# A change to a kernel

A Trainium2 kernel in Tile for eight cores. Each change is traced through the code before it is run; then its result is given, and at the end why.

## The inputs

From the reference program:

~~~python
kernel_name = 'mk_conv_attn_hybrid_d2_conv_nhwc384_r4_77bb5d'
~~~

The reference program's inputs, by name, type and shape, before any split over the cores:

~~~text
x: bfloat16 [8, 32, 32, 96]
L0_conv_Wg: bfloat16 [96, 8]
L0_conv_bg: bfloat16 [8]
L0_conv_W1: bfloat16 [8, 96, 384]
L0_conv_b1: bfloat16 [8, 384]
L0_conv_W2: bfloat16 [8, 384, 96]
L0_conv_b2: bfloat16 [8, 96]
L1_attn_w_attn: bfloat16 [288, 96]
L1_attn_b_attn: bfloat16 [288]
L1_attn_w_proj: bfloat16 [96, 96]
L1_attn_b_proj: bfloat16 [96]
L1_ffn_gate_w: bfloat16 [96, 4]
L1_ffn_gate_b: bfloat16 [4]
L1_ffn_w1: bfloat16 [4, 96, 384]
L1_ffn_b1: bfloat16 [4, 384]
L1_ffn_w2: bfloat16 [4, 384, 96]
L1_ffn_b2: bfloat16 [4, 96]
~~~

## The kernel

This version passes the check below.

~~~python
from contextlib import ExitStack
from concourse import bass, mybir
from concourse.masks import make_identity
from concourse.libnrt import PhysicalAddress, get_dma_mask_from_physical, logical_to_physical_core_id
BF = mybir.dt.bfloat16
F32 = mybir.dt.float32
ACTF = mybir.ActivationFunctionType
ALU = mybir.AluOpType
AX = mybir.AxisListType.X
ENG = mybir.EngineType
def input_shard_spec():
    return {"x": (("core_a", "core_b", "hbm"), None, None, None)}
def kernel(tc, ins, outs):
    nc = tc.nc
    out = outs[0]
    P = 128
    D = 96
    HID = 384
    C = 8
    NE0 = 8
    NE1 = 4
    H = 6
    ins = {k: v[tuple(slice(None) for _ in v.shape)] for k, v in ins.items()}
    out = out[tuple(slice(None) for _ in out.shape)]
    with (
        tc.tile_pool(name="w", bufs=1) as wp,
        tc.tile_pool(name="work", bufs=2) as work,
        tc.tile_pool(name="hbuf", bufs=6) as hp,
        tc.tile_pool(name="pbig", bufs=2, space=bass.MemoryType.PSUM) as pbig,
        tc.tile_pool(name="py", bufs=3, space=bass.MemoryType.PSUM) as py,
        tc.tile_pool(name="psm", bufs=1, space=bass.MemoryType.PSUM) as psm,
        tc.manual_schedule(engines={ENG.Activation, ENG.DVE}),
    ):
        def sm(shape, dt=F32, name="sm"):
            return psm.tile(shape, dt, tag="sm", name=name)
        def yb(shape, dt=F32, name="yb"):
            return py.tile(shape, dt, tag="yb", name=name)
        def mm(o, lhsT, rhs, start=True, stop=True, **kw):
            return nc.tensor.matmul(o, lhsT, rhs, start=start, stop=stop, **kw)
        def blockmask(nblk, per, name):
            t = wp.tile([nblk * per, nblk, D], BF, name=name)
            nc.gpsimd.memset(t[:].rearrange("p a b -> p (a b)").bitcast(F32), 1.0019378662109375)
            nc.gpsimd.affine_select(
                out=t[:], in_=t[:], compare_op=ALU.is_ge, fill=0.0, base=0,
                pattern=[[-per, nblk], [0, D]], channel_multiplier=1,
            )
            nc.gpsimd.affine_select(
                out=t[:], in_=t[:], compare_op=ALU.is_ge, fill=0.0, base=per - 1,
                pattern=[[per, nblk], [0, D]], channel_multiplier=-1,
            )
            return t
        def ones_rows(t, eng):
            eng.memset(t[D : t.shape[0], :].bitcast(F32), 1.0019378662109375)
        x_tok = wp.tile([P, C, D], BF, name="x_tok")
        xf = ins["x"].rearrange("b h w d -> (b h w) d")
        for i, eng in enumerate((nc.sync, nc.scalar)):
            eng.dma_start(
                out=x_tok[:, 4 * i : 4 * i + 4, :].rearrange("p (a c) d -> p a c d", a=2),
                in_=xf[512 * i : 512 * i + 512].rearrange("(a p c) d -> p a c d", a=2, c=2),
            )
        w1 = wp.tile([P, NE0, HID], BF, name="w1")
        w1v = ins["L0_conv_W1"].rearrange("e d f -> d e f")
        ones = wp.tile([P, 1], BF, name="ones")
        nc.vector.memset(ones[:], 1.0)
        tbl = wp.tile([P, 1], BF, name="tbl")
        mhalf = wp.tile([P, 8], F32, name="mhalf")
        nc.vector.memset(mhalf[:], -0.5)
        g3 = wp.tile([D, 32, 3], F32, name="g3")
        nc.vector.memset(g3[:], 1.0 / 3072.0)
        nc.vector.memset(w1[D:P].rearrange("p e f -> p (e f)").bitcast(F32), 0.0)
        nc.scalar.dma_start(out=w1[D : D + 1, :, :], in_=ins["L0_conv_b1"].unsqueeze(0))
        wg0 = wp.tile([D + 1, NE0], BF, name="wg0")
        nc.scalar.dma_start(out=wg0[0:D, :], in_=ins["L0_conv_Wg"][:, :])
        nc.sync.dma_start(out=w1[0:D, 0:2, :], in_=w1v[:, 0:2, :])
        nc.scalar.dma_start(out=wg0[D : D + 1, :], in_=ins["L0_conv_bg"].unsqueeze(0))
        nc.scalar.activation(tbl[:], ones[:], ACTF.Gelu)
        w2 = wp.tile([P, NE0, 3, D], BF, name="w2")
        w2v = ins["L0_conv_W2"].rearrange("e (p g) o -> p e g o", g=3)
        nc.scalar.dma_start(out=w2[:, 0:4], in_=w2v[:, 0:4])
        nc.sync.dma_start(out=w1[0:D, 2:8, :], in_=w1v[:, 2:8, :])
        nc.sync.dma_start(out=w2[:, 4:8], in_=w2v[:, 4:8])
        wat = wp.tile([D, 4, D], BF, name="wat")
        nc.sync.dma_start(out=wat[:, 0:3, :], in_=ins["L1_attn_w_attn"].rearrange("(s r) d -> r s d", s=3))
        nc.sync.dma_start(out=wat[:, 3, :], in_=ins["L1_attn_w_proj"][:, :])
        b2r = wp.tile([C * NE0, D], BF, name="b2r")
        nc.sync.dma_start(
            out=b2r[:], in_=ins["L0_conv_b2"].unsqueeze(0).to_broadcast([C, NE0, D])
        )
        waT = wp.tile([D + 1, 4, D], BF, name="waT")
        nc.sync.dma_start(out=waT[D : D + 1, 0:3, :], in_=ins["L1_attn_b_attn"].rearrange("(o s r) -> o s r", o=1, s=3))
        nc.sync.dma_start(out=waT[D : D + 1, 3, :], in_=ins["L1_attn_b_proj"].unsqueeze(0))
        wg1 = wp.tile([D + 1, NE1], BF, name="wg1")
        nc.sync.dma_start(out=wg1[0:D, :], in_=ins["L1_ffn_gate_w"][:, :])
        nc.sync.dma_start(out=wg1[D : D + 1, :], in_=ins["L1_ffn_gate_b"].unsqueeze(0))
        xnT = wp.tile([P, C * P], BF, name="xnT")
        ones_rows(xnT, nc.vector)
        x2T = wp.tile([P, C * P], BF, name="x2T")
        f1 = wp.tile([P, NE1, HID], BF, name="f1")
        nc.vector.memset(f1[D:P].rearrange("p e f -> p (e f)").bitcast(F32), 0.0)
        nc.sync.dma_start(out=f1[0:D, :, :], in_=ins["L1_ffn_w1"].rearrange("e d f -> d e f"))
        nc.sync.dma_start(out=f1[D : D + 1, :, :], in_=ins["L1_ffn_b1"].unsqueeze(0))
        f2 = wp.tile([P, NE1, 3, D], BF, name="f2")
        nc.sync.dma_start(out=f2[:], in_=ins["L1_ffn_w2"].rearrange("e (p g) o -> p e g o", g=3))
        fb2r = wp.tile([4 * NE1, D], BF, name="fb2r")
        nc.sync.dma_start(
            out=fb2r[:], in_=ins["L1_ffn_b2"].unsqueeze(0).to_broadcast([4, NE1, D])
        )
        ones_rows(x2T, nc.vector)
        ident = wp.tile([P, P], BF, name="ident")
        make_identity(nc, ident[:])
        nc.gpsimd.affine_select(
            out=g3[:], in_=g3[:], compare_op=ALU.is_ge, fill=0.0, base=0,
            pattern=[[-3, 32], [0, 3]], channel_multiplier=1,
        )
        nc.gpsimd.affine_select(
            out=g3[:], in_=g3[:], compare_op=ALU.is_ge, fill=0.0, base=2,
            pattern=[[3, 32], [0, 3]], channel_multiplier=-1,
        )
        b2blk = blockmask(C, NE0, "b2blk")
        fb2blk = blockmask(4, NE1, "fb2blk")
        warm = yb([P, 512], F32, "warm")
        for _ in range(5):
            mm(warm[:], ones[:].to_broadcast([P, P]), ones[:].to_broadcast([P, 512]))
        gram = sm([D, D + 1], F32, "gram")
        for i in range(8):
            xc = x_tok[:, i, :]
            mm(gram[:, 0:D], xc, xc, start=(i == 0), stop=(i == 7), skip_group_check=True)
            mm(gram[:, D : D + 1], xc, ones[:], start=False, stop=(i == 7), skip_group_check=True)
        xT_ps = yb([D, C * P], BF, "xT_ps")
        for i in range(8):
            nc.tensor.transpose(xT_ps[:, i * P : (i + 1) * P], x_tok[:, i, :], ident[:])
        junk = work.tile([D, D], F32, name="junk")
        st = work.tile([D, 3], F32, name="st")
        nc.vector.scalar_tensor_tensor(
            out=junk[:], in0=gram[:, 0:D], scalar=1.0, in1=ident[0:D, 0:D],
            op0=ALU.mult, op1=ALU.mult, accum_out=st[:, 1:2],
        )
        nc.vector.tensor_copy(out=st[:, 0:1], in_=gram[:, D : D + 1])
        nc.vector.tensor_scalar(out=st[:, 2:3], in0=gram[:, D : D + 1], scalar1=-1.0, scalar2=None, op0=ALU.mult)
        ones2 = wp.tile([P, 1], BF, name="ones2")
        nc.vector.tensor_copy(out=ones2[0:D], in_=st[:, 0:1])
        nc.vector.memset(ones2[:], 1.0)
        gst_ps = sm([D, 3], F32, "gst_ps")
        mm(gst_ps[:], g3[:].rearrange("p a b -> p (a b)"), st[:])
        for _ in range(4):
            mm(warm[:], ones2[:].to_broadcast([P, P]), ones2[:].to_broadcast([P, 512]))
        gst = work.tile([D, 3], F32, name="gst")
        nc.vector.tensor_copy(out=gst[:], in_=gst_ps[:])
        gvar = work.tile([D, 2], F32, name="gvar")
        nc.vector.scalar_tensor_tensor(
            out=gvar[:, 0:1], in0=gst[:, 0:1], scalar=gst[:, 2:3], in1=gst[:, 1:2],
            op0=ALU.mult, op1=ALU.add,
        )
        nc.vector.tensor_scalar(
            out=gvar[:, 0:1], in0=gvar[:, 0:1], scalar1=0.0, scalar2=1e-5, op0=ALU.max, op1=ALU.add
        )
        nc.gpsimd.tensor_tensor(out=gvar[:, 1:2], in0=gvar[:, 0:1], in1=mhalf[:D, 0:1], op=ALU.pow)
        for hf in range(2):
            hs = slice(hf * 512, hf * 512 + 512)
            nc.vector.tensor_scalar(
                out=xnT[0:D, hs], in0=xT_ps[:, hs], scalar1=gst[:, 2:3], scalar2=gvar[:, 1:2],
                op0=ALU.add, op1=ALU.mult,
            )
        nc.vector.tensor_tensor(
            out=b2blk[:], in0=b2blk[:], in1=b2r[:].unsqueeze(1).to_broadcast([C * NE0, C, D]), op=ALU.mult
        )
        xlT = wp.tile([D + 1, C * P], BF, name="xlT")
        yT = wp.tile([D + 1, C * P], BF, name="yT")
        va = wp.tile([P, C, H, 17], BF, name="va")
        wqk = wp.tile([D + 1, 2, P], BF, name="wqk")
        cbias = wp.tile([P, P], BF, name="cbias")
        kz = wp.tile([P, H, C * P], BF, name="kz")
        hmask = wp.tile([P, H], F32, name="hmask")
        nc.gpsimd.memset(hmask[:], 1.0)
        nc.gpsimd.affine_select(
            out=hmask[:], in_=hmask[:], compare_op=ALU.is_ge, fill=0.0, base=0, pattern=[[-17, H]], channel_multiplier=1,
        )
        nc.gpsimd.affine_select(
            out=hmask[:], in_=hmask[:], compare_op=ALU.is_ge, fill=0.0, base=16, pattern=[[17, H]], channel_multiplier=-1,
        )
        ones_rows(xlT, nc.gpsimd)
        nc.gpsimd.memset(va[:, :, :, 16:17], 1.0)
        nc.gpsimd.memset(wqk[:], 0.0)
        nc.gpsimd.memset(wqk[D : D + 1, 1, 0 : 17 * H].rearrange("p (h d) -> p h d", d=17)[:, :, 0:1], 1.0)
        nc.gpsimd.memset(cbias[:], 0.0)
        nc.gpsimd.affine_select(
            out=cbias[:], in_=cbias[:], compare_op=ALU.is_ge, fill=-1.0e30, base=0,
            pattern=[[1, P]], channel_multiplier=-1,
        )
        nc.gpsimd.memset(kz[:, 0:3].rearrange("p h t -> p (h t)").bitcast(F32), 0.0)
        nc.gpsimd.memset(kz[:, 3:6].rearrange("p h t -> p (h t)").bitcast(F32), 0.0)
        ones_rows(yT, nc.gpsimd)
        lgpad = {}
        for c0, n in ((0, 4), (4, 2), (6, 2)):
            lgpad[c0] = wp.tile([P, n, 8], F32, name="lgpad%d" % c0)
            nc.gpsimd.memset(lgpad[c0][:], -3.0e38)
        acc = wp.tile([P, C, D], F32, name="acc")
        o_sb = wp.tile([P, C, D], BF, name="o_sb")
        gates = {"f": wp.tile([P, C, NE1], F32, name="gf")}
        def top2(lg, nch, E, name):
            m1 = work.tile([P, nch], F32, name=name + "m1")
            nc.vector.tensor_reduce(out=m1[:], in_=lg[:], axis=AX, op=ALU.max)
            l2 = work.tile([P, nch, E], F32, name=name + "l2")
            nc.vector.tensor_tensor(
                out=l2[:], in0=lg[:], in1=m1[:].unsqueeze(2).to_broadcast([P, nch, E]), op=ALU.is_ge
            )
            nc.vector.scalar_tensor_tensor(
                out=l2[:], in0=l2[:], scalar=-3.0e38, in1=lg[:], op0=ALU.mult, op1=ALU.add
            )
            m2 = work.tile([P, nch], F32, name=name + "m2")
            nc.vector.tensor_reduce(out=m2[:], in_=l2[:], axis=AX, op=ALU.max)
            mask = work.tile([P, nch, E], F32, name=name + "mask")
            nc.vector.tensor_tensor(
                out=mask[:], in0=lg[:], in1=m2[:].unsqueeze(2).to_broadcast([P, nch, E]), op=ALU.is_ge
            )
            return m1, m2, mask
        def conv_gates():
            lp = sm([P, C, NE0], F32, "lp")
            for c in range(C):
                mm(lp[:, c, :], xnT[0 : D + 1, c * P : (c + 1) * P], wg0[:])
            lg = work.tile([P, C, NE0], F32, name="clg")
            nc.vector.tensor_copy(out=lg[:], in_=lp[:])
            m1, m2, mask = top2(lg, C, NE0, "c")
            s = work.tile([P, C], F32, name="cs")
            nc.vector.tensor_tensor(out=s[:], in0=m1[:], in1=m2[:], op=ALU.add)
            d = work.tile([P, C, NE0], F32, name="cd")
            nc.vector.scalar_tensor_tensor(
                out=d[:], in0=s[:].unsqueeze(2).to_broadcast([P, C, NE0]), scalar=-0.5, in1=lg[:],
                op0=ALU.mult, op1=ALU.add,
            )
            yield
            t = work.tile([P, C, NE0], F32, name="ct")
            nc.scalar.activation(t[:], d[:], ACTF.Tanh)
            nc.vector.tensor_scalar(out=t[:], in0=t[:], scalar1=0.5, scalar2=0.5, op0=ALU.mult, op1=ALU.add)
            g = work.tile([P, C, NE0], F32, name="cg")
            nc.vector.tensor_tensor(out=g[:], in0=t[:], in1=mask[:], op=ALU.mult)
            gates["c"] = g
        def conv_bias():
            g = gates["c"]
            gb = work.tile([P, C * NE0], BF, name="cgb")
            nc.vector.tensor_copy(out=gb[:], in_=g[:].rearrange("p c e -> p (c e)"))
            gp = sm([C * NE0, P], BF, "gp")
            nc.tensor.transpose(gp[:], gb[:], ident[:])
            gT = work.tile([C * NE0, P], BF, name="cgT")
            nc.vector.tensor_copy(out=gT[:], in_=gp[:])
            gates["bc"] = bc = wp.tile([P, C, D], F32, name="bc")
            for hf in range(2):
                hs = slice(hf * 4, hf * 4 + 4)
                ap = sm([P, 4, D], F32, "ap")
                mm(ap[:], gT[:], b2blk[:, hs, :])
                yield 1
                nc.vector.tensor_tensor(out=bc[:, hs], in0=ap[:], in1=x_tok[:, hs], op=ALU.add)
                if not hf:
                    yield 5
        def wprep():
            wtp = sm([D, 4, D], BF, "wtp")
            for s in range(4):
                nc.tensor.transpose(wtp[:, s, :], wat[:, s, :], ident[:D, :D])
            nc.vector.tensor_tensor(
                out=fb2blk[:], in0=fb2blk[:], in1=fb2r[:].unsqueeze(1).to_broadcast([4 * NE1, 4, D]), op=ALU.mult
            )
            nc.vector.tensor_copy(out=waT[0:D], in_=wtp[:])
            wv = waT[:, 0:2, :].rearrange("p s (h d) -> p s h d", d=16)
            wo = wqk[:, :, 0 : 17 * H].rearrange("p s (h d) -> p s h d", d=17)
            nc.vector.tensor_scalar(
                out=wo[:, 0, :, 1:17], in0=wv[:, 0], scalar1=0.25, scalar2=None, op0=ALU.mult
            )
            nc.vector.tensor_copy(out=wo[:, 1, :, 1:17], in_=wv[:, 1])
            yield 1
        SAFE = (72.0 / (97.0 * 0.25)) ** 4
        def guard():
            hd16 = wp.tile([D, H, 16], BF, name="hd16")
            nc.gpsimd.memset(hd16[:], 1.0)
            nc.gpsimd.affine_select(
                out=hd16[:], in_=hd16[:], compare_op=ALU.is_ge, fill=0.0, base=0,
                pattern=[[-16, H], [0, 16]], channel_multiplier=1,
            )
            nc.gpsimd.affine_select(
                out=hd16[:], in_=hd16[:], compare_op=ALU.is_ge, fill=0.0, base=15,
                pattern=[[16, H], [0, 16]], channel_multiplier=-1,
            )
            hsum = wp.tile([D, H], F32, name="hsum")
            nc.gpsimd.tensor_copy(out=hsum[:], in_=hd16[:, :, 0])
            yield 2
            gq = sm([D, 2, D], F32, "gq")
            for i in range(2):
                mm(gq[:, i, :], waT[:, i, :], waT[:, i, :], start=i == 0, skip_group_check=True)
            gm = work.tile([D, 2, D], BF, name="gm")
            nc.vector.tensor_tensor(
                out=gm[:], in0=gq[:],
                in1=hd16[:].rearrange("p h d -> p (h d)").unsqueeze(1).to_broadcast([D, 2, D]), op=ALU.mult,
            )
            yield 1
            gp = sm([D, 2, D], F32, "gqk")
            for i in range(2):
                mm(gp[:, i, :], gm[:, i, :], gm[:, 1 - i, :], start=i == 0, skip_group_check=True)
            ga = work.tile([D, D], F32, name="ga")
            nc.vector.tensor_copy(out=ga[:], in_=gp[:, 0, :])
            gj = work.tile([D, D], F32, name="gj")
            gr = work.tile([D, 1], F32, name="gr")
            nc.vector.scalar_tensor_tensor(
                out=gj[:], in0=gp[:, 1, :], scalar=1.0, in1=ga[:], op0=ALU.mult, op1=ALU.mult, accum_out=gr[:],
            )
            yield 1
            gh = sm([1, H], F32, "gh")
            mm(gh[:], gr[:], hsum[:])
            ok = work.tile([1, H], F32, name="ok")
            nc.vector.tensor_scalar(out=ok[:], in0=gh[:], scalar1=SAFE, scalar2=None, op0=ALU.is_le)
            yield 1
            bad = work.tile([1, 1], F32, name="bad")
            nc.vector.tensor_reduce(out=bad[:], in_=ok[:], axis=AX, op=ALU.add)
            flag = wp.tile([1, 1], mybir.dt.int32, name="flag")
            nc.vector.tensor_scalar(
                out=flag[:], in0=bad[:], scalar1=-1.0, scalar2=float(H), op0=ALU.mult, op1=ALU.add
            )
            gates["flag"] = nc.values_load(flag[0:1, 0:1], engines=(ENG.PE, ENG.DVE), min_val=0, max_val=H)
        def shift(c0, n):
            hs = slice(c0 * P, (c0 + n) * P)
            rows = 17 * H
            with tc.If(gates["flag"] > 0):
                mx = work.tile([P, n, H, 2], F32, tag="mx", bufs=1, name="mx")
                nc.vector.memset(mx[:], -3.0e38)
                for h in range(H):
                    qz = work.tile([rows, n * P], BF, tag="qz", bufs=2, name="qz")
                    nc.vector.tensor_scalar(
                        out=qz[:], in0=qf[0:rows, hs], scalar1=hmask[0:rows, h : h + 1], scalar2=None, op0=ALU.mult
                    )
                    for c in range(n):
                        q = c0 + c
                        for i, j0 in enumerate(range(0, q + 1, 4)):
                            js = min(4, q + 1 - j0)
                            rp = sm([P, 4 * P], F32, "rp")
                            mm(rp[:, 0 : js * P], qz[:, c * P : (c + 1) * P], kf[:, j0 * P : (j0 + js) * P],
                               stop=j0 + js <= q, skip_group_check=True)
                            if j0 + js > q:
                                mm(rp[:, (js - 1) * P : js * P], cbias[:], ident[:], start=False, skip_group_check=True)
                            nc.vector.tensor_reduce(
                                out=mx[:, c, h, i : i + 1], in_=rp[:, 0 : js * P], axis=AX, op=ALU.max
                            )
                mn = work.tile([P, n, P], BF, tag="mn", bufs=1, name="mn")
                nc.vector.memset(mn[:], 0.0)
                mv = mn[:, :, 0:rows].rearrange("p c (h d) -> p c h d", d=17)[:, :, :, 0]
                nc.vector.tensor_tensor(out=mv, in0=mx[:, :, :, 0], in1=mx[:, :, :, 1], op=ALU.max)
                nc.vector.tensor_scalar(out=mv, in0=mv, scalar1=-1.0, scalar2=None, op0=ALU.mult)
                sp = sm([P, n * P], F32, "sp")
                mm(sp[:], ident[:], qf[:, hs], stop=False, skip_group_check=True)
                for c in range(n):
                    mm(sp[:, c * P : (c + 1) * P], mn[:, c, :], ident[:], start=False, skip_group_check=True)
                nc.vector.tensor_copy(out=qf[:, hs], in_=sp[:])
        def layernorm(s0, n, dst, name, gaps):
            stt = work.tile([P, n, 6], F32, name=name + "st")
            mvv = work.tile([P, n, 2], F32, name=name + "mv")
            for c in range(n):
                nc.vector.bn_stats(out=stt[:, c, :], in_=acc[:, s0 + c, :])
                if c == 1 and n > 2:
                    yield 1
            for c in range(n):
                nc.vector.bn_aggr(out=mvv[:, c, :], in_=stt[:, c, :])
            ve = work.tile([P, n], F32, name=name + "ve")
            nc.vector.tensor_scalar(out=ve[:], in0=mvv[:, :, 1], scalar1=1e-5, scalar2=None, op0=ALU.add)
            rs = work.tile([P, n], F32, name=name + "rs")
            nc.gpsimd.tensor_tensor(out=rs[:], in0=ve[:], in1=mhalf[:, 0:n], op=ALU.pow)
            yield gaps[0]
            if len(gaps) > 3:
                for _ in range(gaps[3]):
                    yield "m"
            xn = work.tile([P, n, D], BF, name=name + "xn")
            for c in range(n):
                nc.vector.tensor_scalar(
                    out=xn[:, c, :], in0=acc[:, s0 + c, :], scalar1=mvv[:, c, 0:1], scalar2=rs[:, c : c + 1],
                    op0=ALU.subtract, op1=ALU.mult,
                )
                if c == 1 and n > 2:
                    yield 1
            yield gaps[1]
            tp = sm([D, n, P], BF, name + "tp")
            for c in range(n):
                nc.tensor.transpose(tp[:, c, :], xn[:, c, :], ident[:])
            nc.vector.tensor_copy(out=dst, in_=tp[:])
            yield gaps[2]
        qf = wp.tile([P, C * P], BF, name="qf")
        kf = wp.tile([17 * H, C * P], BF, name="kf")
        def qkv(c0, n, gaps, nk=0, g=2):
            hs = slice(c0 * P, (c0 + n) * P)
            if gaps is not None:
                yield from layernorm(c0, n, xlT[0:D, hs].rearrange("d (p c) -> d c p", c=n), "l1", gaps)
            kp = sm([P, n * P], F32, "kp")
            mm(kp[:], wqk[:, 1, :], xlT[:, hs])
            nc.vector.tensor_copy(out=kf[:, hs], in_=kp[0 : 17 * H, :])
            for h in range(nk):
                nc.vector.tensor_scalar(
                    out=kz[0 : 17 * H, h, hs], in0=kf[:, hs], scalar1=hmask[0 : 17 * H, h : h + 1], scalar2=None,
                    op0=ALU.mult,
                )
            for h in range(nk, H):
                rs = slice(17 * h, 17 * h + 17)
                nc.sync.dma_start(out=kz[rs, h, hs], in_=kf[rs, hs])
            yield g
            qp = sm([P, n * P], F32, "qp")
            mm(qp[:], wqk[:, 0, :], xlT[:, hs])
            nc.vector.tensor_copy(out=qf[:, hs], in_=qp[:])
            yield g
            shift(c0, n)
            yield g
            vp = sm([P, n, D], F32, "vp")
            for c in range(n):
                cc = c0 + c
                mm(vp[:, c, :], xlT[:, cc * P : (cc + 1) * P], waT[:, 2, :])
            nc.vector.tensor_copy(
                out=va[:, c0 : c0 + n, :, 0:16],
                in_=vp[:].rearrange("p c (h d) -> p c h d", h=H),
            )
            yield 1
        def moe_units(s0, n, E, xT, w1t, w2t, gkey, last):
            ts = slice(s0 * P, (s0 + n) * P)
            w = n * P
            per = 1024 // w
            cur = {}
            def make(t):
                items = [divmod(per * t + i, 3) for i in range(per)]
                def produce():
                    hps = pbig.tile([P, 1024], F32, tag="big", name="hps")
                    for i, (e, f) in enumerate(items):
                        wv = w1t[:, e, :].rearrange("p (q g) -> p g q", g=3)
                        mm(hps[:, i * w : i * w + w], wv[:, f, :], xT[:, ts])
                    h = hp.tile([P, 1024], BF, tag="h", name="h")
                    nc.scalar.activation(h[:], hps[:], ACTF.Gelu)
                    cur[t] = h
                def consume():
                    h = cur.pop(t)
                    g = gates[gkey]
                    for i, (e, f) in enumerate(items):
                        if f == 0:
                            cur["y"] = yb([P, n, D], F32, "y")
                        y = cur["y"]
                        for c in range(n):
                            mm(y[:, c, :], h[:, i * w + c * P : i * w + (c + 1) * P], w2t[:, e, f, :],
                               start=(f == 0 and c == 0), stop=(f == 2), skip_group_check=True)
                        if f < 2:
                            continue
                        an = acc[:, s0 : s0 + n]
                        if e < E - (2 if not last else 4 if s0 > 2 else 1):
                            split = e == E - (2 if last else 3)
                            if split:
                                tmp = work.tile([P, n, D], F32, tag="part", bufs=2, name="part")
                                cur["part"] = tmp
                            else:
                                tmp = work.tile([P, n, D], F32, tag="tmp", bufs=6, name="tmp")
                            nc.vector.tensor_tensor(
                                out=tmp[:], in0=y[:],
                                in1=g[:, s0 : s0 + n, e : e + 1].to_broadcast([P, n, D]), op=ALU.mult,
                            )
                            hook()
                            if split:
                                continue
                            if not last and e == 0:
                                cur["src"] = gates["bc"][:, s0 : s0 + n] if s0 else tmp[:]
                                if not s0:
                                    continue
                            nc.gpsimd.tensor_tensor(out=an, in0=tmp[:], in1=cur.pop("src", an), op=ALU.add)
                            if not last and not s0 and e == 4:
                                nc.gpsimd.tensor_tensor(out=an, in0=an, in1=gates["bc"][:, 0:n], op=ALU.add)
                            continue
                        dst = (o_sb if last and e == E - 1 else acc)[:, s0 : s0 + n]
                        src = an
                        if not last or s0 < 4:
                            src = cur["part"][:]
                            if last or e == E - 2:
                                dst = src
                        for c in range(n):
                            nc.vector.scalar_tensor_tensor(
                                out=dst[:, c, :], in0=y[:, c, :], scalar=g[:, s0 + c, e : e + 1],
                                in1=src[:, c, :], op0=ALU.mult, op1=ALU.add,
                            )
                            hook()
                        if last and s0 < 4:
                            nc.vector.tensor_tensor(out=o_sb[:, s0 : s0 + n], in0=src, in1=an, op=ALU.add)
                            hook()
                        if not last and e == E - 2:
                            nc.vector.tensor_tensor(out=src, in0=src, in1=an, op=ALU.add)
                return produce, consume
            return [make(t) for t in range(E * 3 // per)]
        o_tiles = {}
        last_p = [None]
        def att_units(c0, n, order):
            cur = {"first": True}
            units = []
            banks = []
            for js in order:
                for h in range(H):
                    for j in js:
                        q0 = max(c0, j)
                        w = (c0 + n - q0) * P
                        if not banks or banks[-1][0] + w > 512:
                            banks.append([0, []])
                        banks[-1][1].append((j, h, q0, w, banks[-1][0]))
                        banks[-1][0] += w
            def make(bb):
                total = sum(b[0] for b in bb)
                items = [(j, h, q0, w, o + 512 * i) for i, b in enumerate(bb) for (j, h, q0, w, o) in b[1]]
                assert all(b[0] == 512 for b in bb[:-1])
                key = (bb[0][1][0][0], bb[0][1][0][1], c0)
                def produce():
                    s_ps = pbig.tile([P, 1024], F32, tag="big", name="s_ps")
                    for j, h, q0, w, o in items:
                        mm(s_ps[:, o : o + w], kz[:, h, j * P : (j + 1) * P], qf[:, q0 * P : q0 * P + w],
                           start=o % 512 == 0, stop=j < c0, skip_group_check=True)
                    for b in range(0, total, 512):
                        diag = [o for j, h, q0, w, o in items if j >= c0 and b <= o < b + 512]
                        while diag:
                            k = 1
                            d = P
                            if len(diag) > 1:
                                d = diag[1] - diag[0]
                                while k < len(diag) and diag[k] - diag[k - 1] == d:
                                    k += 1
                            if diag[0] + d * k > b + 512:
                                k = 1
                                d = P
                            ov = s_ps[:, diag[0] : diag[0] + d * k].rearrange("p (k d) -> p k d", d=d)[:, :, 0:P]
                            mm(ov, ident[:], cbias[:].unsqueeze(1).to_broadcast([P, k, P]), start=False,
                               skip_group_check=True)
                            diag = diag[k:]
                    p = hp.tile([P, 1024], BF, tag="h", name="p")
                    nc.scalar.activation(p[:, 0:total], s_ps[:, 0:total], ACTF.Exp)
                    cur[key] = p
                    last_p[0] = p
                def consume():
                    p = cur.pop(key)
                    if cur["first"]:
                        o_tiles[c0] = yb([P, n, H, 17], F32, "o_ps")
                    o_ps = o_tiles[c0]
                    for j, h, q0, w, o in items:
                        for c in reversed(range(q0, c0 + n)):
                            mm(o_ps[:, c - c0, h, :], p[:, o + (c - q0) * P : o + (c - q0 + 1) * P], va[:, j, h, :],
                               start=cur["first"], stop=(j == c), skip_group_check=True)
                            cur["first"] = False
                return produce, consume
            for i in range(0, len(banks), 2):
                units.append(make(banks[i : i + 2]))
            return units
        def att_finish(c0, n, gaps):
            ts = slice(c0 * P, (c0 + n) * P)
            sl = slice(c0, c0 + n)
            o_ps = o_tiles[c0]
            rden = work.tile([P, n, H], F32, name="rden")
            nc.vector.reciprocal(out=rden[:], in_=o_ps[:, :, :, 16])
            y = work.tile([P, n, D], BF, name="yn")
            nc.vector.tensor_tensor(
                out=y[:].rearrange("p c (h d) -> p c h d", h=H), in0=o_ps[:, :, :, 0:16],
                in1=rden[:].unsqueeze(3).to_broadcast([P, n, H, 16]), op=ALU.mult,
            )
            yield gaps[0]
            tp = sm([D, n * P], BF, "ytp")
            for c in range(n):
                nc.tensor.transpose(tp[:, c * P : (c + 1) * P], y[:, c, :], ident[:])
            nc.vector.tensor_copy(out=yT[0:D, ts], in_=tp[:])
            yield gaps[1]
            pp = sm([P, n, D], F32, "pp")
            yv = yT[:, ts].rearrange("d (a p c) -> d a c p", a=n // 2, c=2)
            for c in range(n):
                mm(pp[:, c, :], yv[:, c // 2, c % 2, :], waT[:, 3, :])
            nc.vector.tensor_tensor(out=acc[:, sl], in0=acc[:, sl], in1=pp[:], op=ALU.add)
            yield from layernorm(
                c0, n, x2T[0:D, ts].rearrange("d (c p) -> d c p", c=n), "l2", gaps[2]
            )
        def ffn_gates(c0, n, gaps, micro):
            sl = slice(c0, c0 + n)
            lp = sm([P, n, NE1], F32, "flg")
            for c in range(n):
                mm(lp[:, c, :], x2T[0 : D + 1, (c0 + c) * P : (c0 + c + 1) * P], wg1[:])
            lgp = lgpad[c0]
            lg = lgp[:, :, 0:NE1]
            nc.vector.tensor_copy(out=lg, in_=lp[:])
            mx = work.tile([P, n, 8], F32, name="fmx")
            for c in range(n):
                nc.vector.max(out=mx[:, c, :], in_=lgp[:, c, :])
            d = work.tile([P, n, NE1], F32, name="fd")
            nc.vector.tensor_tensor(
                out=d[:], in0=lg, in1=mx[:, :, 0:1].to_broadcast([P, n, NE1]), op=ALU.subtract
            )
            gx = work.tile([P, 2, n, NE1], F32, name="fgx")
            ex = gx[:, 1]
            yield gaps[0]
            t = work.tile([P, n, NE1], F32, name="ft")
            nc.scalar.activation(t[:], d[:], ACTF.Tanh, scale=0.5)
            mask = work.tile([P, n, NE1], F32, name="fmask")
            nc.vector.tensor_tensor(
                out=mask[:], in0=lg, in1=mx[:, :, 1:2].to_broadcast([P, n, NE1]), op=ALU.is_ge
            )
            yield gaps[1] or micro
            den = work.tile([P, n, NE1], F32, name="fden")
            nc.vector.tensor_scalar(out=den[:], in0=t[:], scalar1=-1.0, scalar2=1.0, op0=ALU.mult, op1=ALU.add)
            yield micro
            nc.vector.reciprocal(out=den[:], in_=den[:])
            yield micro
            nc.vector.scalar_tensor_tensor(
                out=ex, in0=t[:], scalar=1.0, in1=den[:], op0=ALU.add, op1=ALU.mult
            )
            yield micro
            g = gx[:, 0]
            nc.vector.tensor_tensor(out=g, in0=ex, in1=mask[:], op=ALU.mult)
            yield micro
            zs = work.tile([P, 2, n], F32, name="fzs")
            nc.vector.tensor_reduce(out=zs[:], in_=gx[:], axis=AX, op=ALU.add)
            yield micro
            sg = work.tile([P, n], F32, name="fs")
            nc.vector.scalar_tensor_tensor(
                out=sg[:], in0=zs[:, 1], scalar=1e-9, in1=zs[:, 0], op0=ALU.mult, op1=ALU.add
            )
            yield micro
            nc.vector.reciprocal(out=sg[:], in_=sg[:])
            yield micro
            sgb = sg[:].unsqueeze(2).to_broadcast([P, n, NE1])
            gb = work.tile([P, n, NE1], BF, name="fgb")
            nc.vector.tensor_tensor(out=gb[:], in0=g, in1=sgb, op=ALU.mult)
            nc.vector.tensor_tensor(out=gates["f"][:, sl], in0=g, in1=sgb, op=ALU.mult)
            yield gaps[2]
            gp = sm([n * NE1, P], BF, "fgp")
            nc.tensor.transpose(gp[:], gb[:].rearrange("p c e -> p (c e)"), ident[:])
            gt = work.tile([n * NE1, P], BF, name="fgT")
            nc.vector.tensor_copy(out=gt[:], in_=gp[:])
            yield gaps[3]
            ap = sm([P, n, D], F32, "fap")
            mm(ap[:], gt[:], fb2blk[0 : n * NE1, 0:n, :])
            yield gaps[4]
            nc.vector.tensor_tensor(out=acc[:, sl], in0=acc[:, sl], in1=ap[:], op=ALU.add)
            yield 1
        units = []
        starts = []
        for u in (
            moe_units(0, 2, NE0, xnT, w1, w2, "c", False),
            moe_units(2, 2, NE0, xnT, w1, w2, "c", False),
            moe_units(4, 2, NE0, xnT, w1, w2, "c", False),
            moe_units(6, 2, NE0, xnT, w1, w2, "c", False),
            att_units(0, 4, [[0], [1, 3], [2]]),
            att_units(4, 2, [[0], [1], [2], [3], [4], [5]]),
            att_units(6, 2, [[0], [1], [2], [3], [4], [5], [6], [7]]),
            moe_units(0, 2, NE1, x2T, f1, f2, "f", True),
            moe_units(2, 2, NE1, x2T, f1, f2, "f", True),
            moe_units(4, 2, NE1, x2T, f1, f2, "f", True),
            moe_units(6, 2, NE1, x2T, f1, f2, "f", True),
        ):
            starts.append(len(units))
            units += u
        n = len(units)
        starts.append(n)
        LOOK = 2
        S = starts
        x4 = xlT[0:D, 0 : 4 * P].rearrange("d (a p c) -> d a c p", a=2, c=2)
        bg = [
            (1, conv_bias(), S[2], []),
            (4, wprep(), 12, []),
            (10, guard(), S[3], [1]),
            (S[1] + 1, layernorm(0, 2, x4[:, 0], "l1", [2, 1, 1]), S[3], []),
            (S[2], layernorm(2, 2, x4[:, 1], "l1", [2, 1, 1]), S[4], []),
            (S[2], qkv(0, 4, None, 2, 1), S[4], [3, 4]),
            (S[3] + 2, qkv(4, 2, [2, 2, 2], 0, 1), S[5], []),
            (S[4] + 3, qkv(6, 2, [3, 2, 2]), S[6], []),
            (S[5], att_finish(0, 4, [1, 2, [3, 2, 2]]), S[7], []),
            (S[5], ffn_gates(0, 4, [1, 1, 1, 3, 0], 0), S[7], [8]),
            (S[6], att_finish(4, 2, [1, 1, [1, 1, 1]]), S[9], []),
            (S[7] - 1, att_finish(6, 2, [1, 1, [3, 4, 1, 3]]), S[10], [], True),
            (S[6], ffn_gates(4, 2, [2, 1, 2, 1, 0], 0), S[9] + 1, [10]),
            (S[7], ffn_gates(6, 2, [0, 2, 4, 3, 1], "m"), S[10] + LOOK + 2, [11], True),
        ]
        skips = [0] * len(bg)
        done = set()
        micro = set()
        def step(i):
            r = 0
            while r == 0:
                r = next(bg[i][1], None)
            micro.discard(i)
            if r is None:
                done.add(i)
            elif r == "m":
                micro.add(i)
                skips[i] = 0
            else:
                skips[i] = r - 1
        def hook():
            for i in sorted(micro):
                step(i)
        def steps(t, fine):
            for i, b in enumerate(bg):
                if b[0] <= t and i not in done and all(k in done for k in b[3]) and (not fine or len(b) > 4):
                    if skips[i] > 0:
                        skips[i] -= 1
                    else:
                        step(i)
        for u in range(LOOK):
            units[u][0]()
        cg = conv_gates()
        next(cg)
        ordered = ExitStack()
        early = {S[4], S[4] + 1, S[4] + 2, S[4] + 3}
        for t in range(n):
            if t + LOOK == S[7]:
                ordered.enter_context(tc.manual_schedule(engines={ENG.PE}))
            if t + LOOK == S[4] - 1:
                ordered.enter_context(tc.manual_schedule(engines={ENG.PE}))
            if t + LOOK == S[4] + 4:
                ordered.close()
            for i, b in enumerate(bg):
                if b[2] == t + LOOK:
                    for _ in b[1]:
                        pass
                    micro.discard(i)
                    done.add(i)
            if t + LOOK < n and t + LOOK not in early:
                units[t + LOOK][0]()
            if t + LOOK + 1 in early:
                units[t + LOOK + 1][0]()
            if t == 0:
                next(cg, None)
            steps(t - 1, True)
            units[t][1]()
            steps(t, False)
            if t + LOOK == S[7] + 1:
                keep = yb([P, 512], F32, "keep")
                pv = last_p[0][:, 0:256].unsqueeze(1).to_broadcast([P, 2, 256])
                for _ in range(2):
                    mm(keep[:], ident[:], pv)
        ordered.close()
        late = nc.dram_tensor("late", [7, C * P, D], BF)
        ov = out.rearrange("r h w d -> r (h w) d")
        groups = [(0, 2), (2, 2), (4, 2), (6, 2)]
        with tc.collective(
            replica_groups=[list(range(8))], shared_outs=[late[:, :, :]], sems=len(groups)
        ) as cc:
            for arm in tc.SwitchCoreId([ENG.Pool, ENG.SP], n=128):
                rank = arm.logical % 8
                base = arm.logical - rank
                phys0 = logical_to_physical_core_id(base, 0)
                if rank:
                    pa = PhysicalAddress.from_phys(phys0)
                    mask = get_dma_mask_from_physical(int(arm) % 128, phys0)
                    for k, (c0, n) in enumerate(groups):
                        dst = late[rank - 1, c0 * P : (c0 + n) * P, :].rearrange("(p c) d -> p c d", c=n)
                        cc.remote_dma(
                            dst, o_sb[:, c0 : c0 + n, :], remote_sem=cc.sems[k],
                            pid=pa.pnc, routing_id=pa.rid, dma_engine_mask=mask,
                        )
                else:
                    cc.wait_entry_barrier(synchronizes=[late[:, :, :]])
                    total = sum(
                        bin(get_dma_mask_from_physical(logical_to_physical_core_id(base + r, 0), phys0)).count("1")
                        for r in range(1, 8)
                    )
                    for k, (c0, n) in enumerate(groups):
                        ts = slice(c0 * P, (c0 + n) * P)
                        nc.sync.dma_start(
                            out=ov[0, ts].rearrange("(p c) d -> p c d", c=n), in_=o_sb[:, c0 : c0 + n, :]
                        )
                        src = late[:, c0 * P : (c0 + n) * P, :]
                        cc.wait_inc(cc.sems[k], total, acquire=[src])
                        nc.sync.dma_start(out=ov[1:8, ts], in_=src)
~~~

## The check

Each version is built for the chip and then run in the instruction-level simulator with its race detector on. The run must end, and the outputs must be finite and agree with the reference within bounds. A version can fail by a data race, a semaphore race, a deadlock, NaN or inf, wrong values, a read of memory that it has not written, or a refusal by the build. The simulator fills memory that was never written with NaN and refuses most reads of bytes that still belong to an earlier tile. Tile gives a tile its slot at its first write; tiles of one tag take their slots in the order in which the code first writes them, while other ready work may be reordered; a deadlock over slots is found when the kernel is built.

## Change 1, to the kernel above

~~~diff
--- before.py
+++ after.py
@@ -251,7 +251,7 @@
                 yield 1
                 nc.vector.tensor_tensor(out=bc[:, hs], in0=ap[:], in1=x_tok[:, hs], op=ALU.add)
                 if not hf:
-                    yield 5
+                    yield 6
         def wprep():
             wtp = sm([D, 4, D], BF, "wtp")
             for s in range(4):
~~~

### Trace

1. The diff has one hunk, in `conv_bias`. After the `hf == 0` half writes `bc[:, 0:4]`, the generator yields 6 instead of 5. No shape, operand or instruction changes. What moves is the emission point of the `hf == 1` half: its `ap` matmul (tag `sm`, one PSUM slot, `bufs=1`), and the DVE add into `bc[:, 4:8]`.

2. What the number means. `step` sets `skips[i] = r - 1`, and `steps` lowers that count once per call before it steps again. The entry is `(1, conv_bias(), S[2], [])`, of length 4, so `steps(t - 1, True)` never touches it (`len(b) > 4` is false). It therefore moves only once per trip, in `steps(t, False)`.

3. Unit counts. A conv group has w = 256, per = 1024 // 256 = 4, and 8*3 // 4 = 6 units. So S[0..4] = 0, 6, 12, 18, 24.

4. Hand run of `conv_bias`.
   - t=1: `gb`, transpose, `gT`, first `ap` matmul, yield 1, skips 0.
   - t=2: DVE writes `bc[:, 0:4]`, then yields. Before: skips 4, t=3..6 count down, second `ap` matmul at t=7, `bc[:, 4:8]` at t=8.
   - After: skips 5, t=3..7 count down, second matmul at t=8, `bc[:, 4:8]` at t=9, where the generator ends.

5. Does the forced drain meet it halfway? The drain fires when `b[2] == t + LOOK`, that is 12 == t + 2, at t=10, ahead of that trip's production. The generator ended at t=9, so `for _ in b[1]` finds nothing. Closed.

6. Can the single `sm` slot deadlock? DVE is under `manual_schedule`, so its instructions keep code order. If another `sm` tile were written and read by DVE in code between the `ap` matmul (t=8) and its DVE add (t=9), that tile would wait for `ap` to release while DVE waited in front of the add. Each candidate in that interval must be placed.

7. `wprep` starts at t=4: `wtp` is transposed and copied out in that same step, and at t=5 the generator ends. The slot is free well before t=8. The first `ap` was read at t=2, before `wtp`. Closed.

8. `layernorm(0, 2, ...)` has start S[1] + 1 = 7 and gaps [2, 1, 1].
   - t=7: `bn_stats`, `bn_aggr`, `rs`, yield 2, skips 1 (n=2, so the inner yields do not fire).
   - t=8: skip falls to 0.
   - t=9: `xn` is written, yield 1.
   - t=10: `tp = sm(...)`, transposes, copy.
   
   In t=9 `conv_bias` has index 0 and runs before index 3. The `tp` write therefore follows the `ap` add by a whole trip. The layernorm step at t=9 has no `sm` tile. Closed, with one trip of margin.

9. `guard` starts at 10 with dependency `[1]`; its first step holds only GpSimd work before `yield 2`, and `gq` comes later. `qkv` and the second layernorm start at S[2] = 12 or later. `conv_gates` is exhausted at t=0. The units at t=8 and t=9 use tags `big`, `h`, `yb` and `tmp`, never `sm`. No candidate remains in the interval.

10. Who reads `bc[:, 4:8]`, and when? Group 4 begins at unit 12; `e == 0`, f=2 is its item 2, consumed at t=12 through `cur["src"] = gates["bc"][:, s0 : s0 + n]`. Group 6 begins at t=18. The write at t=9 precedes both in the code, so Tile records an ordinary dependency from the DVE write to the GpSimd read.

11. Readers of the first half. Unit 3 consumes `e == 4` at t=3 and reads `bc[:, 0:2]`; unit 6 reads `bc[:, 2:4]` at t=6. That half is still written at t=2, before the changed yield. `gates["bc"]` is likewise set at t=1. Closed.

12. Do `gT`, `b2blk` and `x_tok` survive one more trip? `cgT` is a work tag with one allocation; `b2blk` was multiplied by `b2r` before the loop and is not rewritten; `x_tok` is not written after its loads. The second matmul keeps its default start, and the 4*96 = 384 fp32 outputs take 1536 bytes, within one 2 KiB bank, the limit the Trainium skill's PSUM page gives for one matmul output. No operand is illegal.

13. Neighbours. At t=8 the matmul sits among PE work scheduled by Tile; PE becomes manual only at t + LOOK = 23, so t=21. At t=9 the DVE add follows unit 9's multiply and precedes `xn`; it needs only the t=8 matmul, whose inputs and slot were ready earlier. No wait points backwards.

14. Forecast: the change delays one half of the bias by one trip with its arithmetic unchanged. The riskiest access is the `ap` hold across t=8 to t=9 in the one `sm` slot; it is closed by the layernorm's `yield gaps[0]` and `yield gaps[1]`, which place `tp` at t=10. The reader at t=12 and the drain at t=10 both come after the write. The version should pass.

Verdict before the run: it passes the check (chance of passing: 96 in 100).

### Result

The version passed the check.

## Why change 1 passed

A near version deadlocked:

~~~text
concourse.bass_interp.DeadlockException: Deadlock detected!
Tile wtp_456 (needed by I-457, InstMatmult from kernel.py::258) is waiting for a slot of tag 'sm' of pool 'psm' (bufs=1); all of that tag's slots are held by ap_454.
Tile y_524 (needed by I-525, InstMatmult from kernel.py::39) is waiting for a slot of tag 'yb' of pool 'py' (bufs=3); all of that tag's slots are held by y_451, y_479, y_507.
Tile h_629 (needed by I-630, InstActivation from kernel.py::427) is waiting for a slot of tag 'h' (without tag= or offset=, a tile's tag is its name) of pool 'hbuf' (bufs=6); all of that tag's slots are held by h_470, h_500, h_522, h_545, h_573, h_594.
[cut]
~~~

From that version to this one:

~~~diff
--- before.py
+++ after.py
@@ -252,5 +252,5 @@
                 nc.vector.tensor_tensor(out=bc[:, hs], in0=ap[:], in1=x_tok[:, hs], op=ALU.add)
                 if not hf:
-                    yield 4
+                    yield 6
         def wprep():
             wtp = sm([D, 4, D], BF, "wtp")
@@ -651,5 +651,5 @@
         bg = [
             (1, conv_bias(), S[2], []),
-            (6, wprep(), 12, []),
+            (4, wprep(), 12, []),
             (10, guard(), S[3], [1]),
             (S[1] + 1, layernorm(0, 2, x4[:, 0], "l1", [2, 1, 1]), S[3], []),
~~~

The risk is the single slot of tag `sm` while DVE keeps code order under `tc.manual_schedule(engines={ENG.Activation, ENG.DVE})`. The second `ap` holds that slot from its matmul until its DVE add one trip later. Another `sm` tile that is written and read by DVE between them closes a cycle.

With `yield 6` the matmul is emitted at t=8 and the add at t=9. `(4, wprep(), 12, [])` puts `wtp` and its copy at t=4, between the two halves. The layernorm's `tp` comes at t=10, after `yield gaps[0]` at t=7 and `yield gaps[1]` at t=9. Nothing else with tag `sm` falls in the gap.

In the near version `yield 4` puts the second matmul at t=6, and `(6, wprep(), ...)` starts in the same trip, behind it. The copy into `waT` therefore precedes the `ap` add of t=7 on DVE. The copy needs `wtp`, `wtp` needs the slot, `ap_454` holds it, and its release needs the add. The first waiter in the message, `wtp_456` held off by `ap_454`, names that pair. The `y_524` and `h_629` waits are likely downstream.

The rule comes from the code and the message. By the hand count either differing line alone would part the two; neither was run alone.

On a chip. No chip run of this version is shown, and a pass in the simulator leaves that open.

The trace in hindsight. The forecast was right. Steps 6 to 8 decided it: they asked which `sm` tile falls between the `ap` matmul at t=8 and the add at t=9, placed `wtp` at t=4, and placed `tp` at t=10. The near version's message shows the slot wait of the cycle that step 6 describes; the DVE half of it follows from the code order. The recount gives S[1]=6, S[2]=12, a drain at t=10, and the first reader of `bc[:, 4:8]` at t=12, as the trace says. The pass settles the doubt about the slot in the simulator's build. No step rested on left-out lines or on a guess.

To carry over. When a yield count or start trip moves in a generator that holds a tile of a one-slot tag across a yield, recount which other tiles of that tag are emitted before the reading instruction on an engine kept in code order.
